# A change to a kernel

A Trainium2 kernel in raw Bass for eight cores. Each change is traced through the code before it is run; then its result is given, and at the end why.

## The inputs

From the reference program:

~~~python
kernel_name = 'mk_adj_preln_d2_adj_r2_b9fc50'
~~~

The reference program's inputs, by name, type and shape, before any split over the cores:

~~~text
x: float32 [8, 1024, 128]
adj: float32 [8, 1024, 1024]
L0_gnn_fc_w: float32 [128, 1024]
L0_gnn_fc_b: float32 [1024]
L0_gnn_q_w: float32 [128, 1]
L0_gnn_q_b: float32 [1]
L0_gnn_k_w: float32 [128, 1]
L0_gnn_k_b: float32 [1]
L0_gnn_fp_w: float32 [1024, 128]
L0_gnn_fp_b: float32 [128]
L1_gnn_w_se: float32 [3, 128]
L1_gnn_b_se: float32 [3]
L1_gnn_conv1_w: float32 [128, 128, 1]
L1_gnn_bn1_g: float32 [128]
L1_gnn_bn1_b: float32 [128]
L1_gnn_bn1_m: float32 [128]
L1_gnn_bn1_v: float32 [128]
L1_gnn_conv2_w: float32 [128, 128, 17]
L1_gnn_bn2_g: float32 [128]
L1_gnn_bn2_b: float32 [128]
L1_gnn_bn2_m: float32 [128]
L1_gnn_bn2_v: float32 [128]
L1_gnn_w_msg: float32 [128, 128]
L1_gnn_b_msg: float32 [128]
L1_gnn_w_ih: float32 [384, 256]
L1_gnn_b_ih: float32 [384]
L1_gnn_w_hh: float32 [384, 128]
L1_gnn_b_hh: float32 [384]
~~~

## The kernel

This version passes the check below. Parts that the changes do not touch are left out, as marked.

~~~python
import math
from contextlib import ExitStack
import numpy as np
import concourse.bass as bass
from concourse import mybir
F32 = mybir.dt.float32
F32R = mybir.dt.float32r
ALU = mybir.AluOpType
ACT = mybir.ActivationFunctionType
AX = mybir.AxisListType
CORES = 8
P = 128
N, D, H, S = 1024, 128, 8, 3
T = N // P
HALF = N // 2
QUARTER = N // 4
W = D + 1
# ... lines 18 to 28 left out
RING = 16
R_ROWS = 2
PARTS = ((0, 5), (5, T))
FIRST_PARTS = ((0, T // 2), (T // 2, T))
JOBS = [(0, *part) for part in FIRST_PARTS] + [(h, 0, T) for h in range(1, H - 2)] + [(h, *part) for part in PARTS for h in (H - 2, H - 1)]
JOB_OF_HEAD = [[job[0] for job in JOBS].index(h) for h in range(H)]
JOBS_DONE = (len(JOBS) - 2, len(JOBS))
ROWS_PROD, ROWS_SQ_N, ROWS_SQ_M = (0, 4), (32, 2), (64, 2)
FEATURES = 96
# ... lines 38 to 47 stand in the diff
for _name, _cols in (("kq_w", 2), ("ident", P), ("fcb", H), ("qk_b", 2), ("bn", 8), ("b_gate", 6), ("b_dist", 2),
                     ("dist_scale", 2), ("minus_lo", 2), ("fp_b", D), ("b_msg", D)):
# ... lines 50 to 59 left out
def build(nc, x, adj_t_in, fc_t_in, fp_in, vecs_in, late_in, raw_in, out, r_dram):
    with ExitStack() as ctx:
        def sb(name, shape, dt=F32):
            return ctx.enter_context(nc.sbuf_tensor(name, shape, dt))
        def sem(name):
            return ctx.enter_context(nc.semaphore(name))
        with nc.sbuf_tensor("ring", [P, RING, N], F32) as ring, nc.sbuf_tensor("adj_t", [P, T, N], F32) as adj_t, \
                nc.sbuf_tensor("x_in", [P, T, D], F32) as x_in, nc.sbuf_tensor("h0", [P, T, D], F32) as h0:
# ... lines 68 to 73 left out
        msg_lo = sb("msg_lo", [P, T, D], F32R)
        msg_hi = sb("msg_hi", [P, T, D], F32R)
        h0_t = sb("h0_t", [P, N])
        x_conv_hi = sb("x_conv_hi", [P, N], F32R)
        with nc.sbuf_tensor("y", [P, T, D], F32) as y:
            pass
        pair_hi, pair_lo = sb("pair_hi", [P, PLANE], F32R), sb("pair_lo", [P, PLANE], F32R)
        with nc.sbuf_tensor("values0", [P, T, W], F32) as values0, nc.sbuf_tensor("values1", [P, T, W], F32) as values1:
            pass
        values = [values0, values1]
        h1_hi, h1_lo = sb("h1_hi", [P, T * W], F32R), sb("h1_lo", [P, T * W], F32R)
        with nc.sbuf_tensor("values2", [P, T, W], F32) as values2:
# ... lines 86 to 88 left out
        with nc.sbuf_tensor("r_row0", [P, N], F32) as r_row0:
            pass
        feat = sb("feat", [P, P, T], F32R)
        with nc.sbuf_tensor("r_row1", [P, N], F32) as r_row1:
            pass
        dist_r = sb("dist_r", [P, N], F32R)
        r_row = [r_row0, r_row1]
        w_msg_dist, b_msg_dist = sb("w_msg_dist", [P, MSG_COLS]), sb("b_msg_dist", [P, MSG_COLS])
        b_dist_diag = sb("b_dist_diag", [P, S])
        kq_sb = sb("kq_sb", [P, T, 2 * H])
        k_low = sb("k_low", [P, T, H])
        r_col = sb("r_col", [P, H, T])
        p_col = sb("p_col", [P, T, H])
        v_col = sb("v_col", [P, T, H])
# ... lines 103 to 108 left out
        w_kq, w_val = w_all[:, 0:KQ], w_all[:, KQ:].rearrange("p (h d) -> p h d", h=2)
        kq_sum_rep = sb("kq_sum_rep", [P, P])
        b_sum = sb("b_sum", [P, H])
        qk_b_sum = sb("qk_b_sum", [P, 1])
        q_shift = sb("q_shift", [P, H])
        fp_acc = sb("fp_acc", [P, D])
        b_out = sb("b_out", [P, D])
        vecs = sb("vecs", [P, VEC_COLS])
        late = sb("late", [P, LATE_COLS])
        ones = sb("ones", [P, P])
        minus_half = sb("minus_half", [P, T])
# ... lines 120 to 122 left out
        with nc.sbuf_tensor("fc_t", [P, H, D], F32) as fc_t, nc.sbuf_tensor("fp", [P, H, D], F32) as fp:
# ... lines 124 to 129 left out
        w_ih_lo = sb("w_ih_lo", [P, 2, 3 * D], F32R)
        conv_hi = sb("conv_hi", [P, 2, PLANE], F32R)
        conv_lo = sb("conv_lo", [P, 2, PLANE], F32R)
        bn_minus = sb("bn_minus", [P, 1])
        nmp_hi, nmp_lo = dist_l, dist_r
        x_conv_lo = sb("x_conv_lo", [P, N], F32R)
        h0_hi, h0_lo = (buf.rearrange("p e i -> p (e i)")[:, 0:N] for buf in (conv_hi, conv_lo))
        w_val_hi, w_val_lo = x_conv_hi[:, 0:(H - 2) * D], x_conv_lo[:, 0:(H - 2) * D]
        layer1 = sb("layer1", [P, 3, N])
        x1 = layer1[:, 0, :].rearrange("p (t d) -> p t d", t=T)
        h1 = layer1[:, 1, :].rearrange("p (t d) -> p t d", t=T)
        h1_t = layer1[:, 2, :]
        raw = layer1[:, :, :].rearrange("p k n -> p (k n)")[:, 0:RAW_COLS]
        taps_raw, ih_raw = raw[:, 0:TAPS * D], raw[:, TAPS * D:RAW_COLS]
        kern = [ring[:, m, :] for m in range(T)]
        msg_dist = ring[:, 12:14, :].rearrange("p k n -> p (k n)")[:, 0:T * MSG_COLS].rearrange("p (t c) -> p t c", t=T)
        msg, coords = msg_dist[:, :, 0:D], msg_dist[:, :, D:MSG_COLS].rearrange("p t c -> p c t")
# ... lines 147 to 150 left out
        feat_l, feat_r = feat[:, 0:4 * S + 4, :], feat[:, SIDE:SIDE + 4 * S + 4, :]
        kern_hi = [kern_hi_tiles[:, m, :] for m in range(T)]
        kern_lo = [kern_lo_tiles[:, m, :] for m in range(T)]
        conv_raw = ring[:, 9, :].rearrange("p (e i) -> p e i", e=2)
        h1_biased, x1_t = ring[:, 10, :].rearrange("p (f e i) -> p f e i", f=2, e=2), ring[:, 11, :]
        x1_blocks = ring[:, T - 1, :]
        x_conv, pair_raw = ring[:, 14, :], ring[:, 14, HALF:N]
        conv_part = ring[:, 13, QUARTER:QUARTER + HALF].rearrange("p (e i) -> p e i", e=2)
        r_gate, gh_half, z_gate = ring[:, 12, :], ring[:, 13, :], ring[:, 15, :]
        step, kept = ring[:, 0, :], ring[:, 1, :]
        out_t = ring[:, 2, :]
# ... lines 162 to 171 left out
        def vec(name):
            return vecs[:, VEC[name][0]:VEC[name][1]]
        ident, bn = vec("ident"), vec("bn").rearrange("p (l v) -> p l v", l=2)
        b_gate_in = vec("b_gate").rearrange("p (s g) -> p s g", s=2)
        b_dist, dist_scale, minus_lo = vec("b_dist"), vec("dist_scale"), vec("minus_lo")
        w_msg, conv1_w, w_dist, w_hh = (late[:, a:b] for a, b in (LATE["w_msg"], LATE["conv1"], LATE["w_dist"],
                                                                 LATE["w_hh"]))
        banks = ctx.enter_context(nc.psum_tensor("banks", [P, 8, HALF], F32))
# ... lines 180 to 182 left out
        slot_b = bank_pair(6)
        r0_ps = [banks[:, 2, :], banks[:, 5, :]]
        w_kq_ps, bias_ps = banks[:, 5, :].rearrange("p (h c) -> p h c", h=H), banks[:, 4, 0:H]
        w_first_ps = banks[:, 0, 0:2 * D]
        kt_ps, km_ps = banks[0:H, 0, 2 * P:3 * P], banks[:, 0, 3 * P:3 * P + H]
        kqv_ps = banks[:, 3:6, 0:3 * (KQ + D)].rearrange("p b (k c) -> p b k c", k=3)
        rt_ps = banks[0:H * T, 3, 0:P]
        w_rest_ps, bout_ps = [banks[:, 6, :], banks[:, 1, 0:2 * D]], slot_b[:, (H - 2) * D:(H - 1) * D]
        b_coord_ps = slot_b[:, (H - 1) * D:(H - 1) * D + S]
        h1_turn_ps = [banks[:, 6:8, :].rearrange("p c n -> p (c n)")[:, 0:5 * P], banks[:, 2, 0:3 * P]]
        conv1_ps, turned_ps = bank_pair(4), [bank_pair(6), banks[:, 1, :]]
        msg_banks = [banks[:, b, 0:3 * MSG_COLS].rearrange("p (k c) -> p k c", k=3) for b in (6, 7, 2)]
        sums_ps = [banks[:, b, :].rearrange("p (e i) -> p e i", e=2) for b in (3, 6)]
        odd_ps = [banks[:, b, 0:WIDE] for b in (0, 7)]
        dist_ps = [bank_pair(1), bank_pair(4)]
# ... lines 198 to 205 stand in the diff
            return o_ps[j % 2][:, i // 3, (i % 3) * W:(i % 3 + 1) * W]
        x_loaded = [sem(f"x_loaded{i}") for i in range(2)]
        vecs_loaded = [sem(f"vecs_loaded{i}") for i in range(2)]
# ... lines 209 to 212 left out
        kq_sum_rep_ready, fp_acc_ready = sem("kq_sum_rep_ready"), sem("fp_acc_ready")
        ln_shift_ready = sem("ln_shift_ready")
        w_product, bout_product = sem("w_product"), sem("bout_product")
# ... lines 216 to 234 left out
        tile_filled, tile_used = sem("tile_filled"), sem("tile_used")
        rden_ready, head_added, y_ready = sem("rden_ready"), sem("head_added"), sem("y_ready")
        x_half_ready, y_tanh_ready, x1_ready = sem("x_half_ready"), sem("y_tanh_ready"), sem("x1_ready")
        h1_turned, h1_t_ready = sem("h1_turned"), sem("h1_t_ready")
        h1_biased_ready = sem("h1_biased_ready")
        x1_blocks_ready, x1_t_loaded = sem("x1_blocks_ready"), sem("x1_t_loaded")
        w_msg_dist_ready, b_diag_ready, b_coord_product = sem("w_msg_dist_ready"), sem("b_diag_ready"), sem("b_coord_product")
        b_msg_dist_ready, feat_clear = sem("b_msg_dist_ready"), sem("feat_clear")
        squares_ready, sq_ready, feat_hi_ready, feat_ready = sem("squares_ready"), sem("sq_ready"), sem("feat_hi_ready"), sem("feat_ready")
        feat_turned, dist_ready = sem("feat_turned"), sem("dist_ready")
        conv1_product, conv_raw_ready = sem("conv1_product"), sem("conv_raw_ready")
        conv_filled, conv_hi_ready, conv_lo_ready = sem("conv_filled"), sem("conv_hi_ready"), sem("conv_lo_ready")
        msg_product, msg_added, msg_ready = sem("msg_product"), sem("msg_added"), sem("msg_ready")
        dist_product, kern_ready, masked_ready = sem("dist_product"), sem("kern_ready"), sem("masked_ready")
        msg_hi_ready, msg_split = sem("msg_hi_ready"), sem("msg_split")
        kern_hi_ready, kern_split = sem("kern_hi_ready"), sem("kern_split")
# ... lines 251 to 256 left out
        h1_hi_ready, h1_split = sem("h1_hi_ready"), sem("h1_split")
        w_hh_hi_ready, w_hh_split = sem("w_hh_hi_ready"), sem("w_hh_split")
        gate_h_product, gate_r_product = sem("gate_h_product"), sem("gate_r_product")
        gate_z_product, gate_n_product = sem("gate_z_product"), sem("gate_n_product")
        gh_ready, r_ready, rgh_ready = sem("gh_ready"), sem("r_ready"), sem("rgh_ready")
# ... lines 262 to 268 stand in the diff
            return buf[:, i * HALF:(i + 1) * HALF]
        def tile_slot(j, t):
            return (T * j + t) % RING
        def token_columns(part):
            return slice(PARTS[part][0] * P, PARTS[part][1] * P)
        def pieces(part):
            a, b = PARTS[part][0] * P, PARTS[part][1] * P
# ... lines 276 to 282 stand in the diff
            return T * 2 * (h // 2) + T * (t // (T // 2)) + 2 * (t % (T // 2)) + h % 2 + 1
        blk = ctx.enter_context(nc.Block())
        def load_x(eng, part):
            span = slice(*LN_PARTS[0][part])
            eng.dma_start(x_in[:, span, :], x[:, span, :]).then_inc(x_loaded[part], 16)
        @blk.sync
        def _(sp):
            load_x(sp, 0)
            sp.dma_start(vecs[:, 0:VEC_FIRST], vecs_in[:, 0:VEC_FIRST]).then_inc(vecs_loaded[0], 16)
            for i in range(2):
                sp.dma_start(half(fc_t.rearrange("p h i -> p (h i)"), i), half(fc_t_in, i)).then_inc(fc_loaded[i], 16)
            sp.dma_start(fp.rearrange("p h d -> p (h d)"), fp_in).then_inc(fp_loaded, 16)
            sp.dma_start(vecs[:, VEC_FIRST:], vecs_in[:, VEC_FIRST:]).then_inc(vecs_loaded[1], 16)
            for i in range(T // 2):
                sp.dma_start(adj_t[:, 2 * i:2 * i + 2, :], adj_t_in[:, 2 * i:2 * i + 2, :]).then_inc(adj_loaded[i], 16)
            sp.wait_ge(r_stored, 16)
            for h in range(1, H):
                if h >= R_ROWS:
                    sp.wait_ge(tile_filled, T * JOB_OF_HEAD[h - R_ROWS + 1])
                sp.dma_start(r_row[h % R_ROWS][:, :], r_dram[h:h + 1, :].to_broadcast([P, N]))\
                  .then_inc(r_loaded[h % R_ROWS], 16)
# ... lines 304 to 316 stand in the diff
            for i in range(len(gate_z_pieces)):
                sp.wait_ge(out_stored[i], 16)
        @blk.gpsimd
        def _(pool):
            pool.memset(ones[:, :], 1.0).then_inc(consts_ready, 1)
            pool.memset(minus_half[:, :], -0.5).then_inc(consts_ready, 1)
            def rstd(layer, part):
                s, span = ln[layer], slice(*LN_PARTS[layer][part])
                pool.wait_ge(s["s_mv"], part + 1)
                pool.tensor_scalar(s["var"][:, span], s["mv"][:, span, 1], EPS, None, ALU.add).then_inc(s["s_var"], 1)
# ... lines 327 to 348 left out
        def _(pe):
# ... lines 350 to 382 left out
            def pair_values(k):
# ... lines 384 to 386 left out
                cols = slice(k // 2 * 2 * D, (k // 2 + 1) * 2 * D)
# ... lines 388 to 421 left out
            pe.transpose(kt_ps, k_part[:, :], ident).then_inc(k_part_turned, 1)
            other_value_weights(6, H)
            pe.wait_ge(k_diag_ready, 1)
            pe.matmul(km_ps, ones[0:H, :], k_diag[:, :], start=True, stop=True).then_inc(k_max_spread, 1)
# ... lines 426 to 431 left out
            def turn_query_rows():
                pe.wait_ge(r_col_ready, 1)
                pe.wait_ge(values_ready, T)
                pe.matmul(rt_ps, r_col[:, :, :].rearrange("p h t -> p (h t)"), ident, start=True, stop=True)\
                  .then_inc(r_turned, 1)
            def output_bias():
                pe.wait_ge(fp_acc_ready, H)
                pe.wait_ge(vecs_loaded[1], 16)
                pe.wait_ge(values_ready, T * 5)
                pe.matmul(bout_ps, ones[:, :], fp_acc[:, :], start=True, stop=False)
                pe.matmul(bout_ps, ident, vec("fp_b"), start=False, stop=True)
                pe.wait_ge(b_diag_ready, 1)
                pe.matmul(b_coord_ps, ones[:, :], b_dist_diag[:, :], start=True, stop=True).then_inc(bout_product, 1)
            def turn_h1(part):
                pe.wait_ge(ln[1]["s_out"], part + 1)
                if part == 0:
                    pe.wait_ge(values_ready, T * H)
                a, b = PARTS[part]
                for t in range(a, b):
                    last = pe.transpose(block(h1_turn_ps[part], t - a), h1[:, t, :], ident)
                last.then_inc(h1_turned, 1)
            def attend(j, side):
                h, first, end = JOBS[j]
# ... lines 455 to 482 left out
            def messages(part):
                pe.wait_ge(h1_t_ready, part + 1)
                for a, b, g in MSG_GROUPS[part]:
                    for t in range(a, b):
                        last = pe.matmul(msg_banks[g][:, t - a, :], block(h1_t, t), w_msg_dist[:, :], start=True, stop=True)
                    last.then_inc(msg_product, 1)
            def first_conv(part):
                if part == 1:
                    pe.wait_ge(conv_hi_ready, 1)
                project(conv1_ps, conv1_w, part, P, conv1_product)
            def turn_features(part):
                pe.wait_ge(feat_clear, 3)
                pe.wait_ge(feat_ready, part + 1)
                a, b = PARTS[part]
                for t in range(a, b):
                    last = pe.transpose(block(turned_ps[part], t - a), feat.bitcast(F32)[:, :, t], ident)
                last.then_inc(feat_turned, 1)
            def convolve(i, side):
                at, odd_at = i * QUARTER, (-1, QUARTER - 2)[i]
                even, mixed, odd = sums_ps[i][:, 0, :], sums_ps[i][:, 1, :], odd_ps[i]
                def product(n, ps, w, v, first=False):
                    for work in side.get(n, ()):
                        work()
                    return pe.matmul(ps, w, v, start=first, stop=False, skip_group_check=True)
                n = 0
                for j in range(EVEN_TAPS):
                    for w in (conv2_hi, conv2_lo):
                        product(n, even, w[:, 2 * j, :], conv_hi[:, 0, at + j:at + j + QUARTER], n == 0)
                        n += 1
                for j in range(1, ODD_TAPS + 1):
                    for w in (conv2_hi, conv2_lo):
                        product(n, odd, w[:, 2 * j - 1, :], conv_hi[:, 1, odd_at + j:odd_at + j + WIDE], n == 2 * EVEN_TAPS)
                        n += 1
                pe.wait_ge(conv_lo_ready, i + 1)
                for j in range(EVEN_TAPS):
                    product(n, even, conv2_hi[:, 2 * j, :], conv_lo[:, 0, at + j:at + j + QUARTER])
                    n += 1
                for j in range(1, ODD_TAPS + 1):
                    product(n, odd, conv2_hi[:, 2 * j - 1, :], conv_lo[:, 1, odd_at + j:odd_at + j + WIDE])
                    n += 1
                pe.wait_ge(pads_ready, 2)
                pe.wait_ge(tap_sum_split, 1)
                pe.wait_ge(pair_hi_ready, i + 1)
                for j in range(EVEN_TAPS):
                    for hi in (True, False):
                        w = (conv2_hi if hi else conv2_lo)[:, 0, :] if j == 0 else (tap_sum_hi if hi else tap_sum_lo)[:, j - 1, :]
                        product(n, mixed, w, pair_hi[:, at + j:at + j + QUARTER])
                        n += 1
                pe.wait_ge(pair_split, i + 1)
                for j in range(EVEN_TAPS):
                    w = conv2_hi[:, 0, :] if j == 0 else tap_sum_hi[:, j - 1, :]
                    last = product(n, mixed, w, pair_lo[:, at + j:at + j + QUARTER])
                    n += 1
                last.then_inc(conv2_product, 1)
            def distances(m):
                if m == 0:
                    pe.wait_ge(dist_ready, 4)
                elif m == 1:
                    pe.wait_ge(conv_hi_ready, 2)
                else:
                    pe.wait_ge(kern_ready, m - 1)
                for i in range(2):
                    last = pe.matmul(half(dist_ps[m % 2], i), block(dist_l, m), half(dist_r, i), start=True, stop=True)
                last.then_inc(dist_product, 1)
            def pass_messages(m):
# ... lines 548 to 559 stand in the diff
                                         stop=(m == T - 1 and n == len(terms) - 1), skip_group_check=True)
                if m == T - 1:
# ... lines 562 to 584 left out
            pe.wait_ge(h1_t_ready, 1)
            pe.wait_ge(head_added, JOBS_DONE[0])
            first_conv(0)
            messages(0)
            pe.wait_ge(conv_filled, 1)
# ... lines 590 to 606 stand in the diff
            gate(gate_n_ps, from_in(2, 0), from_in(2, 1), gate_n_product, by_halves=True)
            for i, (cols, slot) in enumerate(gate_z_pieces):
                if i == 2:
                    pe.wait_ge(gh_ready, 1)
                terms = hidden(1) + from_in(1, 0) + from_in(1, 1)
# ... lines 612 to 615 left out
        def _(act):
            def copy(dst, src):
                return act.activation(dst, src, ACT.Copy)
# ... lines 619 to 673 left out
            for k in range(-1, H - 2):
                if k >= 0:
                    scale_pair(k)
                else:
# ... lines 678 to 681 left out
                    copy(w_val_hi, w_rest).then_inc(w_val_hi_ready, 1)
                if k == 2:
                    act.wait_ge(bout_product, 1)
                    copy(b_msg_dist[:, D:MSG_COLS], b_coord_ps).then_inc(b_msg_dist_ready, 1)
                    copy(b_out[:, :], bout_ps).then_inc(b_out_ready, 1)
                    act.wait_ge(raw_loaded, 16)
                    copy(conv2_hi[:, :, :].rearrange("p k o -> p (k o)"), taps_raw).then_inc(split_hi_ready, 1)
                elif k == 3:
                    copy(w_ih_hi[:, :, :].rearrange("p i n -> p (i n)"), ih_raw).then_inc(split_hi_ready, 1)
                    act.wait_ge(late_loaded, 16)
                    copy(w_hh_hi[:, :], w_hh).then_inc(w_hh_hi_ready, 1)
            def tanh_y(part):
                act.wait_ge(head_added, JOBS_DONE[part])
                span = slice(*PARTS[part])
                act.activation(y_tanh[:, span, :], y[:, span, :], ACT.Tanh, scale=0.5).then_inc(y_tanh_ready, 1)
# ... lines 697 to 702 stand in the diff
                                      conv1_ps[:, cols].rearrange("p (i e) -> p e i", e=2), ACT.Relu,
                                      bias=bn_aff[:, 0, 1:2], scale=bn_aff[:, 0, 0:1])
# ... lines 705 to 710 left out
            def split_pairs_hi(part):
                a, b = token_columns(part).start // 2, token_columns(part).stop // 2
                act.wait_ge(pair_ready, part + 1)
                copy(pair_hi[:, EDGE + a:EDGE + b], pair_raw[:, a:b]).then_inc(pair_hi_ready, 1)
            def copy_features(part):
                cols = token_columns(part)
# ... lines 717 to 723 stand in the diff
            copy(tap_sum_hi[:, :, :], tap_sum).then_inc(tap_sum_hi_ready, 1)
            act.wait_ge(tile_filled, T * len(JOBS))
            act.activation(feat[:, :, :], ones[:, None, 0:T].to_broadcast([P, P, T]), ACT.Copy, scale=0.0).then_inc(feat_clear, 1)
            act.wait_ge(feat_clear, 1)
            act.activation(feat_l[:, Q_HI - 2:Q_HI, :], ones[:, None, 0:T].to_broadcast([P, 2, T]), ACT.Copy, scale=-0.5)
            act.activation(feat_r[:, Q_HI:Q_LO + 1, :], ones[:, None, 0:T].to_broadcast([P, 2, T]), ACT.Copy, scale=-0.5)\
# ... lines 730 to 735 stand in the diff
            conv_input_raw(0)
            for buf in (pair_hi, pair_lo):
                for at in (0, PLANE - EDGE):
                    last = act.activation(buf[:, at:at + EDGE], ones[:, 0:EDGE], ACT.Copy, scale=0.0)
# ... lines 740 to 755 stand in the diff
            def conv_hi_part(i):
                act.wait_ge(conv2_added, i + 1)
# ... lines 758 to 772 stand in the diff
            act.wait_ge(gate_h_product, 1)
            act.activation(gh_half[:, :], gate_h_ps, ACT.Identity, bias=b_gate[:, 2:3], scale=0.5).then_inc(gh_ready, 1)
# ... lines 775 to 782 left out
            for i, (cols, slot) in enumerate(gate_z_pieces):
                act.wait_ge(gate_z_product, i + 1)
                act.activation(z_gate[:, cols], slot, ACT.Tanh, bias=b_gate[:, 1:2], scale=0.5).then_inc(z_tanh_ready, 1)
        @blk.vector
        def _(dve):
# ... lines 788 to 835 left out
            dve.tensor_scalar(k_diag[:, :], ident[0:H, 0:H], k_max[:, 0:1], None, ALU.mult).then_inc(k_diag_ready, 1)
            dve.wait_ge(k_max_spread, 1)
            dve.wait_ge(b_sum_ready, 1)
            dve.tensor_tensor(q_shift[:, :], km_ps, b_sum[:, :], ALU.add).then_inc(q_shift_ready, 1)
            dve.wait_ge(q_shift_ready, 1)
            dve.tensor_tensor(r_col[:, :, :].rearrange("p h t -> p t h"), kq_sb[:, :, H:KQ],
                              q_shift[:, None, :].to_broadcast([P, T, H]), ALU.add).then_inc(q_shifted, 1)
            dve.wait_ge(q_shifted, 1)
            dve.tensor_scalar(r_col[:, :, :], r_col[:, :, :], 0.0, None, ALU.max).then_inc(q_ready, 1)
            dve.tensor_tensor(k_low[:, :, :], kq_sb[:, :, 0:H], km_ps[:, None, :].to_broadcast([P, T, H]), ALU.subtract)\
               .then_inc(k_low_ready, 1)
            def sum_output_bias():
                for h in range(H):
                    if h == 0:
                        dve.tensor_scalar(fp_acc[:, :], fp[:, 0, :], vec("fcb")[:, 0:1], None, ALU.mult)\
                           .then_inc(fp_acc_ready, 1)
                        continue
                    dve.wait_ge(fp_acc_ready, h)
                    dve.scalar_tensor_tensor(out=fp_acc[:, :], in0=fp[:, h, :], scalar=vec("fcb")[:, h:h + 1],
                                             in1=fp_acc[:, :], op0=ALU.mult, op1=ALU.add).then_inc(fp_acc_ready, 1)
            def add_output_bias():
                dve.wait_ge(b_out_ready, 1)
                dve.wait_ge(head_added, JOB_OF_HEAD[5])
                dve.tensor_tensor(y[:, :, :], y[:, :, :], b_out[:, None, :].to_broadcast([P, T, D]), ALU.add)\
                   .then_inc(y_ready, 1)
            def score_tiles(j):
                h, first, end = JOBS[j]
                cols = slice(first * P, end * P)
# ... lines 864 to 869 left out
                for t in range(T):
                    if j == 0 and t % 2 == 0:
                        dve.wait_ge(adj_loaded[t // 2], 16)
                    if T * j + t >= RING:
                        dve.wait_ge(tile_used, T * j + t + 1 - RING)
# ... lines 875 to 878 left out
            def add_head(j):
                h, first, end = JOBS[j]
# ... lines 881 to 899 left out
            def late_biases():
                dve.wait_ge(bn_step, 2)
                dve.tensor_tensor(bn_aff[:, :, 0], bn[:, :, 0], bn_tmp[:, :, 1], ALU.mult).then_inc(bn_step, 1)
                dve.wait_ge(bn_step, 3)
                dve.tensor_tensor(bn_tmp[:, :, 0], bn[:, :, 2], bn_aff[:, :, 0], ALU.mult).then_inc(bn_step, 1)
                dve.tensor_scalar(bn_minus[:, :], bn_aff[:, 1, 0:1], -1.0, None, ALU.mult)
                dve.wait_ge(bn_step, 4)
                dve.tensor_tensor(bn_aff[:, :, 1], bn[:, :, 1], bn_tmp[:, :, 0], ALU.subtract).then_inc(bias_ready, 1)
                dve.tensor_tensor(b_gate[:, 0:2], b_gate_in[:, 0, 0:2], b_gate_in[:, 1, 0:2], ALU.add)
                dve.tensor_copy(b_gate[:, 2:3], b_gate_in[:, 1, 2:3]).then_inc(bn_step, 1)
                dve.wait_ge(bn_step, 5)
                dve.tensor_scalar(b_gate[:, :], b_gate[:, :], 0.5, None, ALU.mult).then_inc(bias_ready, 1)
                dve.tensor_scalar(b_dist_diag[:, :], ident[:, 0:S], b_dist[:, 1:2], None, ALU.mult).then_inc(b_diag_ready, 1)
                dve.wait_ge(vecs_loaded[1], 16)
                dve.tensor_copy(b_msg_dist[:, 0:D], vec("b_msg")).then_inc(b_msg_dist_ready, 1)
            def split_lo(n, lo, whole, hi):
                dve.wait_ge(split_hi_ready, n + 1)
                dve.tensor_tensor(lo, whole, hi.bitcast(F32), ALU.subtract).then_inc(split_ready, 1)
            def first_output(part):
                span = slice(*PARTS[part])
                dve.wait_ge(y_tanh_ready, part + 1)
                dve.scalar_tensor_tensor(out=x1[:, span, :], in0=y_tanh[:, span, :], scalar=0.5,
                                         in1=x_in[:, span, :], op0=ALU.mult, op1=ALU.add).then_inc(x1_ready, 1)
                dve.wait_ge(x1_ready, part + 1)
                moments(1, x1, part)
            def split_conv_in(part):
                cols = slice(token_columns(part).start // 2, token_columns(part).stop // 2)
# ... lines 927 to 933 left out
            def split_pairs_lo(part):
                cols = slice(token_columns(part).start // 2, token_columns(part).stop // 2)
# ... lines 936 to 946 left out
            def messages(part):
                dve.wait_ge(b_msg_dist_ready, 2)
                for a, b, g in MSG_GROUPS[part]:
                    dve.wait_ge(msg_product, g + 1)
                    dve.tensor_tensor(msg_dist[:, a:b, :], msg_banks[g][:, 0:b - a, :],
                                      b_msg_dist[:, None, :].to_broadcast([P, b - a, MSG_COLS]), ALU.add).then_inc(msg_added, 1)
            def features(part):
# ... lines 954 to 978 left out
                dve.tensor_tensor(q_lo, sums, q_hi.bitcast(F32), ALU.subtract).then_inc(feat_ready, 1)
            def rectify_messages():
                dve.wait_ge(msg_added, 3)
                dve.tensor_scalar(msg, msg, 0.0, None, ALU.max).then_inc(msg_ready, 1)
            def mask_kernel(m):
                dve.wait_ge(kern_ready, m + 1)
                dve.tensor_tensor(kern[m], kern[m], adj_t[:, m, :], ALU.mult).then_inc(masked_ready, 1)
            def split_messages():
                dve.wait_ge(msg_hi_ready, 1)
                dve.wait_ge(x1_ready, 2)
                dve.tensor_tensor(msg_lo[:, :, :], msg, msg_hi[:, :, :].bitcast(F32), ALU.subtract).then_inc(msg_split, 1)
# ... lines 990 to 995 stand in the diff
                x_even, x_odd = (half(x_conv, i).rearrange("p (i e) -> p e i", e=2)[:, e, :] for e in range(2))
                part = conv_part
                dve.wait_ge(conv2_product, i + 1)
                if i == 1:
                    dve.wait_ge(conv2_added, 1)
                dve.wait_ge(h1_biased_ready, 1)
                dve.scalar_tensor_tensor(out=part, in0=sums_ps[i], scalar=scale, in1=h1_biased[:, i], op0=ALU.mult,
                                         op1=ALU.add).then_inc(conv_mixed, 1)
                dve.wait_ge(conv_mixed, 2 * i + 1)
                dve.scalar_tensor_tensor(out=part[:, 1, :], in0=sums_ps[i][:, 0, :], scalar=minus, in1=part[:, 1, :],
                                         op0=ALU.mult, op1=ALU.add).then_inc(conv_mixed, 1)
                dve.scalar_tensor_tensor(out=x_even, in0=odd[:, i:i + QUARTER], scalar=scale, in1=part[:, 0, :],
                                         op0=ALU.mult, op1=ALU.add)
                dve.wait_ge(conv_mixed, 2 * i + 2)
                dve.scalar_tensor_tensor(out=x_odd, in0=odd[:, i + 1:i + 1 + QUARTER], scalar=minus, in1=part[:, 1, :],
                                         op0=ALU.mult, op1=ALU.add).then_inc(conv2_added, 1)
            def conv_lo_part(i):
                dve.wait_ge(x_conv_hi_ready, i + 1)
                dve.scalar_tensor_tensor(out=half(x_conv_lo, i), in0=half(x_conv, i), scalar=0.0,
                                         in1=half(x_conv_hi, i).bitcast(F32), op0=ALU.max,
                                         op1=ALU.subtract).then_inc(x_conv_ready, 1)
# ... lines 1017 to 1025 left out
            for j in range(len(JOBS)):
# ... lines 1027 to 1038 left out
                elif j == JOB_OF_HEAD[2]:
                    dve.tensor_scalar(x_in[:, :, :], x_in[:, :, :], 0.5, None, ALU.add).then_inc(x_half_ready, 1)
# ... lines 1041 to 1047 left out
                elif j == JOB_OF_HEAD[5]:
                    sum_taps()
                    dve.wait_ge(w_hh_hi_ready, 1)
                    dve.tensor_tensor(w_hh_lo[:, :], w_hh, w_hh_hi[:, :].bitcast(F32), ALU.subtract).then_inc(w_hh_split, 1)
# ... lines 1052 to 1089 stand in the diff
                   .then_inc(nmp_ready, 1)
            dve.wait_ge(x1_t_loaded, X1_MOVES)
            dve.tensor_tensor(kept[:, :], h1_t[:, :], x1_t[:, :], ALU.add).then_inc(kept_ready, 1)
            dve.wait_ge(gh_ready, 1)
            for i in range(2):
                dve.wait_ge(r_ready, i + 1)
                dve.scalar_tensor_tensor(out=half(gh_half, i), in0=half(r_gate, i), scalar=1.0, in1=half(gh_half, i),
                                         op0=ALU.add, op1=ALU.mult).then_inc(rgh_ready, 1)
            for i in range(2):
                dve.wait_ge(gate_n_product, i + 1)
                dve.wait_ge(rgh_ready, i + 1)
                dve.tensor_tensor(half(r_gate, i), gate_n_ps[i], half(gh_half, i), ALU.add).then_inc(n_added, 1)
            for i in range(2):
                dve.wait_ge(n_ready, i + 1)
                dve.tensor_tensor(half(step, i), half(h1_t, i), half(r_gate, i), ALU.subtract).then_inc(step_ready, 1)
# ... lines 1105 to 1111 stand in the diff
                dve.scalar_tensor_tensor(out=out_t[:, cols], in0=out_t[:, cols], scalar=0.5, in1=kept[:, cols],
                                         op0=ALU.mult, op1=ALU.add).then_inc(out_ready, 1)
# ... lines 1114 to 1120 left out
def kernel(**inputs):
# ... lines 1122 to 1132 left out
    b_dist = np.zeros((FEATURES, 2), np.float32)
    for side, groups in enumerate(((ROWS_PROD, ROWS_SQ_M), (ROWS_PROD, ROWS_SQ_N))):
# ... lines 1135 to 1143 left out
    for side, groups in enumerate((((S, 3 * S), (64 + S, 64 + 2 * S)), ((2 * S, 4 * S), (32 + S, 32 + 2 * S)))):
# ... lines 1145 to 1150 left out
    vec_parts = dict(
        ident=np.eye(P, dtype=np.float32), k_rep=np.broadcast_to(l0("k_w"), (P, P)),
# ... lines 1153 to 1157 left out
        b_dist=b_dist, dist_scale=dist_scale, minus_lo=minus_lo, fp_b=rows(l0("fp_b")), b_msg=rows(l1("b_msg")))
# ... lines 1159 to 1163 left out
    shared = dict(
        fc_t=np.ascontiguousarray(l0("fc_w").reshape(D, H, D).transpose(2, 1, 0).reshape(P, H * D)),
        fp=np.ascontiguousarray(l0("fp_w").reshape(H, D, D).transpose(1, 0, 2).reshape(P, H * D)),
# ... lines 1167 to 1179 left out
~~~

## The check

Each version is built for the chip and then run in the instruction-level simulator with its race detector on. The run must end, and the outputs must be finite and agree with the reference within bounds. A version can fail by a data race, a semaphore race, a deadlock, NaN or inf, wrong values, a read of memory that it has not written, or a refusal by the build. The simulator fills memory that was never written with NaN and refuses most reads of bytes that still belong to an earlier tile. The race detector takes semaphore waits and drains, with what follows from them, as order. Queue order serves between TensorE's matmuls and transposes, except in the row-tile case below; on another engine it does not order a compute instruction's write after an earlier compute instruction's read, whatever the distance. It also counts as data races, when nothing orders them, two engines on one PSUM bank and 32-partition quadrant, reads included; two matmuls from different row tiles of one tiling mode into one bank and quadrant; and two Pool instructions in which different Q7 cores both read or both write the same 16 partitions, the cores being counted from each operand's start partition. A wait on an engine's compute instruction covers its earlier compute instructions. Most reads of SBUF or PSUM bytes last written under another tensor's name are refused, padding included.

## Change 1, to the kernel above

~~~diff
--- before.py
+++ after.py
@@ -38,10 +38,8 @@
 Q_HI, Q_LO = 4 * S + 2, 4 * S + 3
 SIDE = 32
 BLOCK = 32
-X1_MOVES = 16 * (P // BLOCK) ** 2
+X1_MOVES = 2 * 16 * (P // BLOCK) ** 2
 MSG_COLS = D + S
-FULL_TILES = (6, 7)
-SPLIT_TILES = T - len(FULL_TILES)
 MSG_GROUPS = (((0, 3, 0), (3, 5, 1)), ((5, 8, 2),))
 VEC = {}
 _at = 0
@@ -198,8 +196,7 @@
         nmp_ps = [banks[:, 3, :], banks[:, 0, :]]
         gate_h_ps, gate_r_ps = bank_pair(1), bank_pair(4)
         gate_n_ps = [banks[:, 0, :], banks[:, 3, :]]
-        gate_z_pieces = [(slice(0, HALF), banks[:, 6, :]), (slice(HALF, HALF + QUARTER), banks[:, 7, 0:QUARTER]),
-                         (slice(HALF + QUARTER, N), banks[:, 1, 0:QUARTER])]
+        gate_z_pieces = [(slice(i * QUARTER, (i + 1) * QUARTER), banks[:, b, 0:QUARTER]) for i, b in enumerate((6, 7, 1, 2))]
         def first_values(t):
             return kqv_ps[:, t // 3, t % 3, KQ:]
         def o_block(j, i):
@@ -262,7 +259,7 @@
         z_tanh_ready, kept_ready = sem("z_tanh_ready"), sem("kept_ready")
         n_added, n_ready, step_ready = sem("n_added"), sem("n_ready"), sem("step_ready")
         step_scaled, out_ready = sem("step_scaled"), sem("out_ready")
-        out_stored = [sem(f"out_stored{i}") for i in range(3)]
+        out_stored = [sem(f"out_stored{i}") for i in range(4)]
         def block(buf, t):
             return buf[:, t * P:(t + 1) * P]
         def half(buf, i):
@@ -276,7 +273,8 @@
             cuts = [a] + [c for c in (HALF,) if a < c < b] + [b]
             return [slice(c, d) for c, d in zip(cuts, cuts[1:])]
         LN_PARTS = (((0, 4), (4, T)), PARTS)
-        DIST_STEPS = (2, 8, 20, 31, 44, 60, 76)
+        EARLY_DIST_STEPS, DIST_STEPS = (65, 70), (2, 10, 24, 36, 52)
+        DIST_AHEAD = len(EARLY_DIST_STEPS) + len(DIST_STEPS)
         def values_done(h, t):
             if h < 2:
                 return T * h + t + 1
@@ -304,13 +302,16 @@
                 if h == R_ROWS - 1:
                     sp.dma_start(raw, raw_in).then_inc(raw_loaded, 16)
                     sp.dma_start(late[:, :], late_in).then_inc(late_loaded, 16)
-            sp.wait_ge(x1_blocks_ready, 1)
-            for q in range(P // BLOCK):
-                for b in range(P // BLOCK):
-                    src = x1_blocks[q * BLOCK:(q + 1) * BLOCK, :].rearrange("p (t d) -> p t d", t=T)
-                    dst = x1_t[b * BLOCK:(b + 1) * BLOCK, :].rearrange("p (t n) -> p t n", t=T)
-                    sp.dma_start(dst[:, :, q * BLOCK:(q + 1) * BLOCK], src[:, :, b * BLOCK:(b + 1) * BLOCK])\
-                      .then_inc(x1_t_loaded, 16)
+            for part, (first, end) in enumerate(PARTS):
+                sp.wait_ge(x1_blocks_ready, part + 1)
+                if part == 0:
+                    sp.wait_ge(tile_used, T * (len(JOBS) - 1))
+                for q in range(P // BLOCK):
+                    for b in range(P // BLOCK):
+                        src = x1_blocks[q * BLOCK:(q + 1) * BLOCK, :].rearrange("p (t d) -> p t d", t=T)
+                        dst = x1_t[b * BLOCK:(b + 1) * BLOCK, :].rearrange("p (t n) -> p t n", t=T)
+                        sp.dma_start(dst[:, first:end, q * BLOCK:(q + 1) * BLOCK],
+                                     src[:, first:end, b * BLOCK:(b + 1) * BLOCK]).then_inc(x1_t_loaded, 16)
             for i, (cols, _) in enumerate(gate_z_pieces):
                 sp.wait_ge(out_ready, i + 1)
                 sp.dma_start(out[:, cols], out_t[:, cols]).then_inc(out_stored[i], 16)
@@ -548,12 +549,8 @@
                 if m == 0:
                     pe.wait_ge(msg_split, 1)
                     pe.wait_ge(conv2_added, 1)
-                if m in FULL_TILES:
-                    pe.wait_ge(masked_ready, m + 1)
-                    terms = ((msg, kern),)
-                else:
-                    pe.wait_ge(kern_split, m + 1)
-                    terms = ((msg_hi, kern_hi), (msg_lo, kern_hi), (msg_hi, kern_lo))
+                pe.wait_ge(kern_split, m + 1)
+                terms = ((msg_hi, kern_hi), (msg_lo, kern_hi), (msg_hi, kern_lo))
                 for i in range(2):
                     for n, (sent, tiles) in enumerate(terms):
                         last = pe.matmul(nmp_ps[i], sent[:, m, :], half(tiles[m], i), start=(m == 0 and n == 0),
@@ -590,17 +587,19 @@
             pe.wait_ge(split_ready, 2)
             pe.wait_ge(pads_ready, 1)
             pe.wait_ge(head_added, JOBS_DONE[1])
-            convolve(0, {46: [lambda: turn_h1(1)], 51: [lambda: turn_features(0)], 57: [lambda: messages(1)],
-                         60: [lambda: first_conv(1)], 76: [lambda: turn_features(1)]})
+            side = {40: [lambda: turn_h1(1)], 47: [lambda: messages(1)], 49: [lambda: turn_features(0)],
+                    51: [lambda: first_conv(1)], 54: [lambda: turn_features(1)]}
+            side |= {n: [lambda m=m: distances(m)] for m, n in enumerate(EARLY_DIST_STEPS)}
+            convolve(0, side)
             pe.wait_ge(conv_filled, 2)
-            convolve(1, {n: [lambda m=m: distances(m)] for m, n in enumerate(DIST_STEPS)})
+            convolve(1, {n: [lambda m=m: distances(m)] for m, n in enumerate(DIST_STEPS, len(EARLY_DIST_STEPS))})
             for m in range(T):
                 pass_messages(m)
-                if m < T - len(DIST_STEPS):
-                    distances(m + len(DIST_STEPS))
+                if m < T - DIST_AHEAD:
+                    distances(m + DIST_AHEAD)
             pe.wait_ge(kern_ready, T)
             pe.wait_ge(w_hh_split, 1)
-            pe.wait_ge(h1_split, 1)
+            pe.wait_ge(h1_split, 2)
             gate(halves(gate_h_ps), hidden(2), [], gate_h_product)
             pe.wait_ge(x_conv_ready, 2)
             gate(halves(gate_r_ps), hidden(0) + from_in(0, 0), from_in(0, 1), gate_r_product, by_halves=True)
@@ -697,6 +696,10 @@
             def copy_h1_t(part):
                 act.wait_ge(h1_turned, part + 1)
                 act.activation(h1_t[:, token_columns(part)], h1_turn_ps[part], ACT.Relu).then_inc(h1_t_ready, 1)
+            def split_h1_hi(part):
+                cols = token_columns(part)
+                act.wait_ge(h1_t_ready, part + 1)
+                copy(h1_hi[:, cols], h1_t[:, cols]).then_inc(h1_hi_ready, 1)
             def conv_input(part, buf, at):
                 cols = token_columns(part)
                 return act.activation(buf[:, :, at + cols.start // 2:at + cols.stop // 2],
@@ -717,7 +720,8 @@
                 act.wait_ge(feat_turned, part + 1)
                 turned = turned_ps[part][:, 0:cols.stop - cols.start]
                 copy(dist_l[:, cols], turned).then_inc(dist_ready, 1)
-                copy(dist_r[0:SIDE, cols], turned[SIDE:2 * SIDE, :]).then_inc(dist_ready, 1)
+                if part == 0:
+                    copy(dist_r[0:SIDE, cols], turned[SIDE:2 * SIDE, :]).then_inc(dist_ready, 1)
             tanh_y(0)
             act.wait_ge(tap_sum_ready, 1)
             act.wait_ge(tile_used, T * (len(JOBS) - 1))
@@ -730,6 +734,7 @@
                .then_inc(feat_clear, 1)
             act.activation(dist_r[:, :], ones[:, None, :].to_broadcast([P, T, P]), ACT.Copy, scale=0.0).then_inc(feat_clear, 1)
             copy_h1_t(0)
+            split_h1_hi(0)
             act.wait_ge(bias_ready, 2)
             conv_input_hi(0)
             tanh_y(1)
@@ -740,16 +745,13 @@
             last.then_inc(pads_ready, 1)
             split_pairs_hi(0)
             copy_h1_t(1)
-            act.wait_ge(h1_t_ready, 2)
+            split_h1_hi(1)
             act.activation(h1_biased[:, :, :, :], h1_t.rearrange("p (f i e) -> p f e i", f=2, e=2), ACT.Identity,
                            bias=bn_aff[:, 1, 1:2]).then_inc(h1_biased_ready, 1)
             copy_features(0)
             conv_input_hi(1)
+            copy_features(1)
             conv_input_raw(1)
-            copy_features(1)
-            split_pairs_hi(1)
-            act.wait_ge(msg_ready, 1)
-            copy(msg_hi[:, :, :], msg).then_inc(msg_hi_ready, 1)
             def split_kernel_hi(m):
                 act.wait_ge(masked_ready, m + 1)
                 copy(kern_hi[m], kern[m]).then_inc(kern_hi_ready, 1)
@@ -758,15 +760,18 @@
                 act.activation(half(x_conv_hi, i), half(x_conv, i), ACT.Relu).then_inc(x_conv_hi_ready, 1)
             for m in range(T):
                 act.wait_ge(dist_product, m + 1)
-                if m == T - 1:
-                    act.wait_ge(x1_t_loaded, X1_MOVES)
                 act.activation(kern[m], dist_ps[m % 2], ACT.Exp, scale=2.0).then_inc(kern_ready, 1)
-                if 0 < m <= SPLIT_TILES:
+                if m == 0:
+                    split_pairs_hi(1)
+                else:
                     split_kernel_hi(m - 1)
-                if m == 3:
+                if m == 2:
+                    act.wait_ge(msg_ready, 1)
+                    copy(msg_hi[:, :, :], msg).then_inc(msg_hi_ready, 1)
+                if m == 4:
                     conv_hi_part(0)
+            split_kernel_hi(T - 1)
             conv_hi_part(1)
-            copy(h1_hi[:, 0:N], h1_t[:, :]).then_inc(h1_hi_ready, 1)
             act.wait_ge(nmp_product, 1)
             for i in range(2):
                 copy(half(nmp_hi, i), nmp_ps[i]).then_inc(nmp_hi_ready, 1)
@@ -990,6 +995,18 @@
             def split_kernel_lo(m):
                 dve.wait_ge(kern_hi_ready, m + 1)
                 dve.tensor_tensor(kern_lo[m], kern[m], kern_hi[m].bitcast(F32), ALU.subtract).then_inc(kern_split, 1)
+            def split_h1_lo(part):
+                cols = token_columns(part)
+                dve.wait_ge(h1_hi_ready, part + 1)
+                dve.tensor_tensor(h1_lo[:, cols], h1_t[:, cols], h1_hi[:, cols].bitcast(F32), ALU.subtract).then_inc(h1_split, 1)
+            def turn_x1(part):
+                cols = token_columns(part)
+                dve.wait_ge(x1_ready, part + 1)
+                dve.transpose(x1_blocks[:, cols], layer1[:, 0, cols]).then_inc(x1_blocks_ready, 1)
+            def copy_last_features():
+                cols = token_columns(1)
+                dve.wait_ge(feat_turned, 2)
+                dve.tensor_copy(dist_r[0:SIDE, cols], turned_ps[1][SIDE:2 * SIDE, 0:cols.stop - cols.start]).then_inc(dist_ready, 1)
             def conv_add(i):
                 scale, minus = bn_aff[:, 1, 0:1], bn_minus[:, 0:1]
                 odd = odd_ps[i]
@@ -1052,38 +1069,40 @@
                 elif j == JOBS_DONE[0] - 1:
                     dve.wait_ge(x_half_ready, 1)
                     first_output(0)
+                    turn_x1(0)
                     normalise(1, x1, h1, 0)
                 elif j == JOBS_DONE[0]:
                     split_tap_sums()
+            split_h1_lo(0)
             first_output(1)
             split_conv_in(0)
             messages(0)
             normalise(1, x1, h1, 1)
             split_pairs_lo(0)
             features(0)
-            dve.wait_ge(x1_ready, 2)
-            dve.transpose(x1_blocks, layer1[:, 0, :]).then_inc(x1_blocks_ready, 1)
+            split_h1_lo(1)
             messages(1)
             features(1)
+            rectify_messages()
+            copy_last_features()
+            turn_x1(1)
             split_conv_in(1)
-            rectify_messages()
+            mask_kernel(0)
             split_pairs_lo(1)
-            mask_kernel(0)
-            split_messages()
             mask_kernel(1)
             split_kernel_lo(0)
+            mask_kernel(2)
+            split_kernel_lo(1)
             conv_add(0)
-            for m in range(2, T):
+            split_messages()
+            for m in range(3, T):
                 mask_kernel(m)
-                if m - 1 < SPLIT_TILES:
-                    split_kernel_lo(m - 1)
-                if m == 3:
-                    conv_lo_part(0)
-                if m == 6:
-                    conv_add(1)
+                split_kernel_lo(m - 1)
+            dve.wait_ge(x1_t_loaded, X1_MOVES)
+            split_kernel_lo(T - 1)
+            conv_add(1)
+            conv_lo_part(0)
             conv_lo_part(1)
-            dve.wait_ge(h1_hi_ready, 1)
-            dve.tensor_tensor(h1_lo[:, 0:N], h1_t[:, :], h1_hi[:, 0:N].bitcast(F32), ALU.subtract).then_inc(h1_split, 1)
             for i in range(2):
                 dve.wait_ge(nmp_hi_ready, i + 1)
                 dve.tensor_tensor(half(nmp_lo, i), nmp_ps[i], half(nmp_hi, i).bitcast(F32), ALU.subtract)\
@@ -1105,7 +1124,7 @@
             dve.wait_ge(kept_ready, 1)
             for i, (cols, _) in enumerate(gate_z_pieces):
                 dve.wait_ge(z_tanh_ready, i + 1)
-                dve.wait_ge(step_ready, 1 if i == 0 else 2)
+                dve.wait_ge(step_ready, 1 + i // 2)
                 dve.scalar_tensor_tensor(out=out_t[:, cols], in0=z_gate[:, cols], scalar=1.0, in1=step[:, cols],
                                          op0=ALU.subtract, op1=ALU.mult).then_inc(step_scaled, 1)
                 dve.wait_ge(step_scaled, i + 1)
~~~

### Trace

**Step 1. Hunks in order.**
- `X1_MOVES` doubles; `FULL_TILES` and `SPLIT_TILES` go.
- `gate_z_pieces` becomes four quarters on banks 6, 7, 1, 2.
- `out_stored` has four semaphores.
- `EARLY_DIST_STEPS` moves two `distances` calls into `convolve(0)`.
- SP sends x1_blocks to x1_t in two parts.
- `pass_messages` always uses the three split terms.
- The PE side table moves, and `h1_split` is awaited at 2.
- ACT gains `split_h1_hi`. Part 1's dist_r copy leaves ACT, `copy_features(1)` moves ahead of `conv_input_raw(1)`, and the `x1_t_loaded` wait leaves the Exp loop.
- DVE gains `split_h1_lo`, `turn_x1` and `copy_last_features`, its order changes, and the `x1_t_loaded` wait appears before `split_kernel_lo(T - 1)`.
- The DVE tail waits `step_ready` at `1 + i // 2`.

**Step 2. x1_t count.** Each part issues 4 × 4 = 16 DMAs of 16, so two parts give 512. `X1_MOVES = 2 * 16 * 4 ** 2` = 512. The only waits on it are for the full count, so partial increments cannot satisfy one.

**Step 3. Is slot 7 free for `turn_x1(0)`?** JOBS has 2 + 5 + 4 = 11 entries; jobs 7 to 10 are (6,0,5), (7,0,5), (6,5,8), (7,5,8). `x1_blocks = ring[:, T - 1, :]` is slot 7. Job 8's tile 7 has index 71, slot 7; job 10's tile 7 is 87, also slot 7. `x1_ready` 1 follows `y_tanh_ready` 1, which follows `head_added` 9, so job 8 has been consumed. Job 10 covers `cols = slice(first * P, end * P)` = 640:1024, while `turn_x1(0)` writes 0:640. Whether the tile is stored at those columns of the slot lies in the left-out lines 875 to 878, so this point stays open.

For x1_t, slot 11, the last tile is 8·9 + 3 = 75. SP's `wait_ge(tile_used, 80)` covers it.

**Step 4. h1 splits.** `split_h1_hi(part)` waits `h1_t_ready` part + 1 and copies columns 0:640, then 640:1024. `split_h1_lo` waits `h1_hi_ready` 1, then 2; PE waits `h1_split` 2. Between them the parts cover all N columns. What else lives in h1_hi before (values1 was closed at that address) is last used by an attend job. Job 9 is (6,5,8), job 10 is (7,5,8); which of the `values` buffers they use is in left-out lines, so no finding is drawn.

**Step 5. dist_ready.** `distances(0)` waits for 4. ACT gives dist_l and dist_r for part 0 and dist_l for part 1, which is 3; DVE's `copy_last_features` gives the fourth. No lower value is awaited, so the mixture of engines does not confuse the wait.

Can it deadlock? PE at step 54 needs `feat_ready` 2, from DVE `features(1)`, which precedes `copy_last_features`. `features(1)` itself follows `messages(1)` on DVE, whose products PE issues at step 47. No cycle here.

**Step 6. Does anything separate the two readers of bank 1?** Part 1's features land in `turned_ps[1]`, which is `banks[:, 1, :]`. After the change ACT runs, in `copy_features(1)`:

`act.wait_ge(feat_turned, part + 1)`, then `copy(dist_l[:, cols], turned)`.

DVE runs, in `copy_last_features`:

`dve.wait_ge(feat_turned, 2)`, then `dve.tensor_copy(dist_r[0:SIDE, cols], turned_ps[1][SIDE:2 * SIDE, ...])`.

Both wait for the same value, 2, from the same PE instruction. ACT reads `turned` over its partitions, including 32:64, columns 0:384 of bank 1. DVE reads partitions 32:64 of the same columns.

For an order, DVE would need a semaphore from ACT's dist_l copy, or ACT one from DVE's copy. ACT's copy increments `dist_ready`, which only PE awaits. DVE's preceding calls are `features(1)` and `rectify_messages`, which waits `msg_added` 3, DVE's own count. ACT's preceding call is `conv_input_hi(1)`, which depends on PE's conv1 product. None of these places one reader after the other.

The Trainium skill's PSUM page states that ScalarE and VectorE reading one bank and quadrant at once is a collision, reads included. Before the change both copies were on ACT's queue, so there was only one reading engine. This is an unordered pair on bank 1, quadrant 1, and the finding stands.

**Step 7. Exp into slot 7.** `kern[7]` is `ring[:, 7, :]`, the same bytes as `x1_blocks`. The removed line `act.wait_ge(x1_t_loaded, X1_MOVES)` held `act.activation(kern[m], ...)` at m = 7 until SP's DMAs had read x1_blocks. Is it replaced? The DVE wait follows `mask_kernel(7)`, which waits `kern_ready` 8, hence follows that Exp.

Other ways in: ACT at m = 7 has waited `dist_product` 8, `masked_ready` 6 from the preceding `split_kernel_hi(5)`, `msg_ready`, and `conv2_added` 1. None follows a DMA completion. The DMA read of slot 7 and ACT's write of it are unordered. The DMA page of the Trainium skill offers the completion semaphore as the order to rely on, and ACT no longer has it. Second finding.

**Step 8. Banks 4 and 5.** `dist_ps[1]` and `conv1_ps` are both `bank_pair(4)`. `distances(1)` now runs at step 70 of `convolve(0)`, after `conv_hi_ready` 2 and `dist_ready` 4. Earlier `dist_ready` 4 came from ACT after `conv_input_raw(1)`; now `copy_features(1)` precedes it. `conv_input_raw`'s body is left out; if it reads `conv1_ps` through `conv_input`, whether ACT's read and PE's write are ordered depends on which instruction raises `conv_hi_ready` to 2. This is a likely third case, not needed for the verdict.

**Step 9. Gate quarters.** Piece 2 and piece 3 use banks 1 and 2, the banks of `gate_h_ps = bank_pair(1)`. PE waits `gh_ready` 1 at i == 2 before either is written, and queue order carries that on to i = 3. The step halves: i = 0, 1 need half 0, `step_ready` 1; i = 2, 3 need half 1, `step_ready` 2. `1 + i // 2` matches. The four stores each have a semaphore and SP awaits each one.

**Step 10. Full split.** `pass_messages(7)` waits `kern_split` 8; DVE runs `split_kernel_lo(0)` to `(7)`, and ACT runs `split_kernel_hi(0)` to `(7)`, the last after the loop. The counts agree. Whether `kern_hi_tiles[7]` has room is in left-out lines.

**Step 11. Weighing.** Two unordered pairs rest on printed lines alone: ACT and DVE reading bank 1, quadrant 1, after the same `feat_turned` 2; and ACT's Exp into slot 7 against SP's outgoing reads. A third on banks 4 and 5 is probable. The bank 1 pair is met first in program order, as it precedes every distance product. No deadlock, build fault or wrong count was found ahead of it. The expected outcome is a data race report.

Verdict before the run: it fails with a data race (chance of passing: 4 in 100).

### Result

The version failed with a data race.

~~~text
PsumBankConflict: PSUM bank conflict (core 0): Activation READ(banks) and the earlier DVE READ(banks) both use PSUM bank 1, partitions 32-63, and nothing orders them: the earlier instruction is DVE instruction #291 and engine Activation is only synchronized with DVE instructions through #289.
Prior Instruction I-2146 : DVE TensorCopy wait:S[feat_turned]>=2 out=[dt.float32r@dist_r_set+640:[[1024, 32], [1, 384]]] in=[dt.float32@banks_set+131584:[[4096, 32], [1, 384]]]  update:S[dist_ready]++1
Current Instruction I-1594 : ACT Activation wait:S[feat_turned]>=2 out=[dt.float32r@dist_l_set+640:[[1032, 128], [1, 384]]] in=[dt.float32@banks_set+512:[[4096, 128], [1, 384]], 0, 1, 0] func=ActivationFunctionType.Copy  update:S[dist_ready]++1
~~~

## Trying a fix

Step 6 found this: Activation, the current I-1594, and DVE, the earlier I-2146, read bank 1, partitions 32-63, both after `feat_turned` 2. DVE needs `dist_ready` 3, ACT's dist_l copy. Steps 7 and 8 are mended too: the Exp into slot 7, and likely banks 4 and 5.

~~~diff
--- before.py
+++ after.py
@@ -751,6 +751,6 @@
             copy_features(0)
             conv_input_hi(1)
+            conv_input_raw(1)
             copy_features(1)
-            conv_input_raw(1)
             def split_kernel_hi(m):
                 act.wait_ge(masked_ready, m + 1)
@@ -761,4 +761,6 @@
             for m in range(T):
                 act.wait_ge(dist_product, m + 1)
+                if m == T - 1:
+                    act.wait_ge(x1_t_loaded, X1_MOVES)
                 act.activation(kern[m], dist_ps[m % 2], ACT.Exp, scale=2.0).then_inc(kern_ready, 1)
                 if m == 0:
@@ -1007,4 +1009,5 @@
                 cols = token_columns(1)
                 dve.wait_ge(feat_turned, 2)
+                dve.wait_ge(dist_ready, 3)
                 dve.tensor_copy(dist_r[0:SIDE, cols], turned_ps[1][SIDE:2 * SIDE, 0:cols.stop - cols.start]).then_inc(dist_ready, 1)
             def conv_add(i):
~~~

ACT supplies three counts of `dist_ready` and DVE the fourth, so DVE's read follows ACT's, and `distances(1)` follows `conv_input_raw(1)`. The Exp of tile 7 follows all 512 counts of the moves. ACT needs nothing that DVE does after `copy_last_features` to reach its dist_l copy, and SP's moves need only `turn_x1(1)`, so no cycle appears. The left-out places of `kern_hi_tiles` and `kern_lo_tiles` remain the main risk. Chance of passing: 82 in 100.

The patched version passed the check.

The run confirms the patch as a whole, in the simulator only (not run on a chip). It cures the reported pair and gives up the overlap of the two bank 1 copies. No run tested the Exp wait or the swap alone. The swap rests on the left-out body of `conv_input_raw` and takes back the earlier `copy_features(1)`. "SP's moves need only `turn_x1(1)`" is false: part 0 also awaits `tile_used` 80.

## Why change 1 failed

The rule that decides the case is in the check's text and on the Trainium skill's PSUM page: two engines on one bank and 32-partition quadrant conflict, reads included. Before the change both copies stood on ACT, so a single engine read the bank.

On a chip. A chip would be harmed whenever the two reads overlap: the PSUM page measured ScalarE-read with VectorE-read raising `PSUM_COLLISION`, with colliding readers mostly getting wrong data. This kernel on a chip: not run.

The trace in hindsight. The forecast was right, and by the reported pair: Step 6 decided it.

Step 7's second fault follows from the printed lines, though the run of the change reported only the first pair. The patched version closes it by putting the wait for `x1_t_loaded` back before the Exp of tile 7. No run shows that fault by itself.

Step 8's "a likely third case" stays open. It rested on the left-out body of `conv_input_raw`, and the patched version restored the old order, so its pass does not tell whether the swap was needed.

Step 3's doubt about slot 7 was not settled by reading, since the tile code is left out. The patched version still keeps `x1_blocks` there, and its run reported nothing.

Step 4 named the wrong buffer when it put `values1` at the address of `h1_hi`. `values0` and `values1` are closed together before `h1_hi` and `h1_lo` are allocated in that order with the same size, so `h1_hi` should take the bytes of `values0`, and `h1_lo` those of `values1`. Which `values` buffers the last jobs use, and Step 10's room for tile 7, likewise rested on left-out lines.

To carry over. When one of two copies out of a PSUM bank moves to another engine, look for an order between the two readers: a shared wait on the PE instruction that wrote the data does not order them, and two engines that touch one bank and 32-partition quadrant with nothing ordering them conflict, even if both only read.
